# Reordering the expert loop's start-up on the vector engine: first row transposes, gate table and hidden-layer halves, with the gate table moved to another PSUM bank and step

A Trainium2 kernel in raw Bass, reviewed for correctness before it was run.

## The reference

~~~python
import numpy as np
import jax
import jax.numpy as jnp
def _softmax(x, axis=-1):
    return jax.nn.softmax(x, axis=axis)
def _gelu(x):
    return jax.nn.gelu(x, approximate=True)
def _silu(x):
    return jax.nn.silu(x)
def _sigmoid(x):
    return jax.nn.sigmoid(x)
def _layernorm(x, axis=-1, eps=1e-05):
    m = jnp.mean(x, axis=axis, keepdims=True)
    v = jnp.var(x, axis=axis, keepdims=True)
    return (x - m) / jnp.sqrt(v + eps)
def _scatter_add(tgt, idx, src, axis=0):
    return tgt.at[idx].add(src)
def _segment_sum(src, seg, n):
    return jax.ops.segment_sum(src, seg, n)
kernel_name = 'mk_metaformer_d1_conv_nchw1024_r4_504821'
def setup_inputs(seed: int=0):
    np.random.seed(seed)
    _w = jnp.asarray
    def _rec_inputs():
        import jax
        import jax.numpy as jnp
        _gk = jax.random.key(seed)
        x = -0.000125 + 0.9999 * jax.random.normal(jax.random.fold_in(_gk, 1), (8, 256, 16, 16), jnp.float32)
        return x
    x = _rec_inputs()
    def _L0_conv_setup():
        import jax, jax.numpy as jnp
        import numpy as np
        from jax import lax
        GROUPS = 32
        EPS = 1e-05
        def _bilinear_resize(img, oh, ow):
            H, W = (img.shape[-2], img.shape[-1])
            def idx(n_in, n_out):
                x = (jnp.arange(n_out, dtype=jnp.float32) + 0.5) * (n_in / n_out) - 0.5
                x = jnp.clip(x, 0.0, n_in - 1)
                i0 = jnp.floor(x).astype(jnp.int32)
                i1 = jnp.minimum(i0 + 1, n_in - 1)
                return (i0, i1, x - i0)
            r0, r1, tr = idx(H, oh)
            c0, c1, tc = idx(W, ow)
            top = img[..., r0, :]
            bot = img[..., r1, :]
            row = top + (bot - top) * tr[:, None]
            left = row[..., c0]
            right = row[..., c1]
            return left + (right - left) * tc
        key = jax.random.key(seed)
        ks = jax.random.split(key, 12)
        b, c, h, w = (8, 256, 16, 16)
        cg = c // GROUPS
        s = 1.0 / np.sqrt(cg)
        inp = {'x': jax.random.normal(ks[0], (b, c, h, w), jnp.float32), 'w1': jax.random.normal(ks[1], (cg, cg), jnp.float32) * s, 'b1': jax.random.normal(ks[2], (cg,), jnp.float32) * 0.01, 'gn_gamma': jnp.ones((cg,), jnp.float32), 'gn_beta': jnp.zeros((cg,), jnp.float32), 'w_dw': jax.random.normal(ks[3], (cg, 1, 3, 3), jnp.float32) * (1.0 / 3.0), 'b_dw': jax.random.normal(ks[4], (cg,), jnp.float32) * 0.01, 'w_pw': jax.random.normal(ks[5], (cg, cg), jnp.float32) * s, 'b_pw': jax.random.normal(ks[6], (cg,), jnp.float32) * 0.01, 'w_fp': jax.random.normal(ks[7], (cg, cg), jnp.float32) * s, 'b_fp': jax.random.normal(ks[8], (cg,), jnp.float32) * 0.01}
        return inp
    _L0_conv_all = _L0_conv_setup()
    _L0_conv_in = {k: v for k, v in _L0_conv_all.items() if k in ('w1', 'b1', 'gn_gamma', 'gn_beta', 'w_dw', 'b_dw', 'w_pw', 'b_pw', 'w_fp', 'b_fp')}
    del _L0_conv_all
    def _L0_ffn_setup():
        import jax, jax.numpy as jnp
        import numpy as np
        TOP_K = 2
        key = jax.random.key(seed)
        ks = jax.random.split(key, 6)
        B, L, D, E, F = (2, 512, 256, 8, 1024)
        x = jax.random.normal(ks[0], (B, L, D), dtype=jnp.float32)
        Wg = jax.random.normal(ks[1], (D, E), dtype=jnp.float32) * D ** (-0.5)
        W1 = jax.random.normal(ks[2], (E, D, F), dtype=jnp.float32) * D ** (-0.5)
        b1 = jnp.zeros((E, F), dtype=jnp.float32)
        W2 = jax.random.normal(ks[3], (E, F, D), dtype=jnp.float32) * F ** (-0.5)
        b2 = jnp.zeros((E, D), dtype=jnp.float32)
        return {'x': x, 'Wg': Wg, 'W1': W1, 'b1': b1, 'W2': W2, 'b2': b2}
    _L0_ffn_all = _L0_ffn_setup()
    _L0_ffn_in = {k: v for k, v in _L0_ffn_all.items() if k in ('Wg', 'W1', 'b1', 'W2', 'b2')}
    del _L0_ffn_all
    return {'x': x, 'L0_conv_w1': _L0_conv_in['w1'], 'L0_conv_b1': _L0_conv_in['b1'], 'L0_conv_gn_gamma': _L0_conv_in['gn_gamma'], 'L0_conv_gn_beta': _L0_conv_in['gn_beta'], 'L0_conv_w_dw': _L0_conv_in['w_dw'], 'L0_conv_b_dw': _L0_conv_in['b_dw'], 'L0_conv_w_pw': _L0_conv_in['w_pw'], 'L0_conv_b_pw': _L0_conv_in['b_pw'], 'L0_conv_w_fp': _L0_conv_in['w_fp'], 'L0_conv_b_fp': _L0_conv_in['b_fp'], 'L0_ffn_Wg': _L0_ffn_in['Wg'], 'L0_ffn_W1': _L0_ffn_in['W1'], 'L0_ffn_b1': _L0_ffn_in['b1'], 'L0_ffn_W2': _L0_ffn_in['W2'], 'L0_ffn_b2': _L0_ffn_in['b2']}
def reference(x, L0_conv_w1, L0_conv_b1, L0_conv_gn_gamma, L0_conv_gn_beta, L0_conv_w_dw, L0_conv_b_dw, L0_conv_w_pw, L0_conv_b_pw, L0_conv_w_fp, L0_conv_b_fp, L0_ffn_Wg, L0_ffn_W1, L0_ffn_b1, L0_ffn_W2, L0_ffn_b2):
    import jax
    import jax.numpy as jnp
    def _L0_conv_ref(x, w1, b1, gn_gamma, gn_beta, w_dw, b_dw, w_pw, b_pw, w_fp, b_fp):
        import jax, jax.numpy as jnp
        import numpy as np
        from jax import lax
        GROUPS = 32
        EPS = 1e-05
        def _bilinear_resize(img, oh, ow):
            H, W = (img.shape[-2], img.shape[-1])
            def idx(n_in, n_out):
                x = (jnp.arange(n_out, dtype=jnp.float32) + 0.5) * (n_in / n_out) - 0.5
                x = jnp.clip(x, 0.0, n_in - 1)
                i0 = jnp.floor(x).astype(jnp.int32)
                i1 = jnp.minimum(i0 + 1, n_in - 1)
                return (i0, i1, x - i0)
            r0, r1, tr = idx(H, oh)
            c0, c1, tc = idx(W, ow)
            top = img[..., r0, :]
            bot = img[..., r1, :]
            row = top + (bot - top) * tr[:, None]
            left = row[..., c0]
            right = row[..., c1]
            return left + (right - left) * tc
        b, c, h, w = x.shape
        cg = c // GROUPS
        bg = b * GROUPS
        gx = x.reshape(bg, cg, h, w)
        x_h = gx.mean(axis=3, keepdims=True)
        x_w = gx.mean(axis=2, keepdims=True)
        cat = jnp.concatenate([x_h, jnp.transpose(x_w, (0, 1, 3, 2))], axis=2)
        hw = jnp.einsum('oc,bcln->boln', w1, cat) + b1[None, :, None, None]
        xh_g, xw_g = (hw[:, :, :h], hw[:, :, h:])
        gated = gx * jax.nn.sigmoid(xh_g) * jax.nn.sigmoid(jnp.transpose(xw_g, (0, 1, 3, 2)))
        mu = gated.mean(axis=(-2, -1), keepdims=True)
        var = gated.var(axis=(-2, -1), keepdims=True)
        x1 = (gated - mu) / jnp.sqrt(var + EPS) * gn_gamma[None, :, None, None] + gn_beta[None, :, None, None]
        dw = lax.conv_general_dilated(gx, w_dw, window_strides=(1, 1), padding=((1, 1), (1, 1)), feature_group_count=cg, dimension_numbers=('NCHW', 'OIHW', 'NCHW'))
        dw = dw + b_dw[None, :, None, None]
        x2 = jnp.einsum('oc,bchw->bohw', w_pw, dw) + b_pw[None, :, None, None]
        freq_mag = jnp.abs(jnp.fft.rfft2(gx, norm='ortho'))
        fm = freq_mag.mean(axis=-1)
        fmap = _bilinear_resize(fm, h, w)
        freq_feat = fmap[:, None] * w_fp.sum(axis=1)[None, :, None, None] + b_fp[None, :, None, None]
        s1 = jax.nn.softmax(x1.mean(axis=(-2, -1)), axis=-1)
        s2 = jax.nn.softmax(x2.mean(axis=(-2, -1)), axis=-1)
        wts = jnp.einsum('bc,bchw->bhw', s1, x2) + jnp.einsum('bc,bchw->bhw', s2, x1)
        weights = wts[:, None] + freq_feat
        return (gx * jax.nn.sigmoid(weights)).reshape(b, c, h, w)
    def _L0_ffn_ref(x, Wg, W1, b1, W2, b2):
        import jax, jax.numpy as jnp
        import numpy as np
        TOP_K = 2
        b, l, d = x.shape
        E = Wg.shape[1]
        xt = x.reshape(b * l, d)
        N = xt.shape[0]
        S = jax.nn.sigmoid(xt @ Wg)
        G, I = jax.lax.top_k(S, TOP_K)
        h = jax.nn.gelu(jnp.einsum('nd,edf->enf', xt, W1) + b1[:, None, :])
        y = jnp.einsum('enf,efd->end', h, W2) + b2[:, None, :]
        combine = jnp.zeros((N, E), dtype=x.dtype).at[jnp.arange(N)[:, None], I].add(G)
        out = jnp.einsum('ne,end->nd', combine, y)
        return out.reshape(b, l, d)
    def _gn(v, G=32, eps=1e-05):
        B_, C_, H_, W_ = v.shape
        g = v.reshape(B_, G, C_ // G, H_, W_)
        m = jnp.mean(g, axis=(2, 3, 4), keepdims=True)
        s = jnp.var(g, axis=(2, 3, 4), keepdims=True)
        return ((g - m) / jnp.sqrt(s + eps)).reshape(v.shape)
    def _ln_c(v, eps=1e-06):
        m = jnp.mean(v, axis=1, keepdims=True)
        s = jnp.var(v, axis=1, keepdims=True)
        return (v - m) / jnp.sqrt(s + eps)
    def _ln_t(v, eps=1e-05):
        m = jnp.mean(v, axis=-1, keepdims=True)
        s = jnp.var(v, axis=-1, keepdims=True)
        return (v - m) / jnp.sqrt(s + eps)
    def _to_tokens(v):
        B_, C_, H_, W_ = v.shape
        return v.reshape(B_, C_, H_ * W_).transpose(0, 2, 1)
    def _from_tokens(t, like):
        B_, C_, H_, W_ = like.shape
        return t.transpose(0, 2, 1).reshape(B_, C_, H_, W_)
    x = x + _L0_conv_ref(_ln_c(x), L0_conv_w1, L0_conv_b1, L0_conv_gn_gamma, L0_conv_gn_beta, L0_conv_w_dw, L0_conv_b_dw, L0_conv_w_pw, L0_conv_b_pw, L0_conv_w_fp, L0_conv_b_fp)
    t = _to_tokens(x)
    t = t + _L0_ffn_ref(_ln_t(t), L0_ffn_Wg, L0_ffn_W1, L0_ffn_b1, L0_ffn_W2, L0_ffn_b2)
    x = _from_tokens(t, x)
    return x
_drawn_inputs = setup_inputs
def setup_inputs(seed=0):
    import zlib
    import numpy as np
    out = dict(_drawn_inputs(seed))
    spreads = {'L0_conv_gn_gamma': (1.0, 0.2),
     'L0_conv_gn_beta': (0.0, 0.1),
     'L0_ffn_b1': (0.0, 0.1),
     'L0_ffn_b2': (0.0, 0.1)}
    factors = {'L0_conv_b1': 155.131, 'L0_conv_b_dw': 6.02, 'L0_conv_b_pw': 12.567, 'L0_conv_b_fp': 2.799}
    for name, (base, spread) in spreads.items():
        noise = np.random.default_rng([zlib.crc32(name.encode()), seed]).standard_normal(out[name].shape)
        drawn = base * np.exp(spread * noise) if base else spread * noise
        out[name] = jnp.asarray(drawn.astype(out[name].dtype))
    for name, factor in factors.items():
        out[name] = (out[name] * factor).astype(out[name].dtype)
    return out
~~~

## The kernel before

This version passed the check below.

Parts that the change does not touch are left out, as marked.

~~~python
from contextlib import ExitStack
import numpy as np
import concourse.bass as bass
from concourse import mybir
ALU = mybir.AluOpType
ACT = mybir.ActivationFunctionType
AX_X = mybir.AxisListType.X
F32 = mybir.dt.float32
F16 = mybir.dt.float16
I32 = mybir.dt.int32
U32 = mybir.dt.uint32
U8 = mybir.dt.uint8
P = 128
B, C, H, W = 8, 256, 16, 16
PX = H * W
NTOK = B * PX
NBLK = NTOK // P
CG = 8
HALVES = C // P
NT = B * HALVES
PAD = H + 2
KW = W // 2 + 1
NF = H * KW
NMIX = 2 * NF + H + W
TAPS = 3
E, F, TOP_K = 8, 1024, 2
DC, FC = C // P, F // P
SLOTS_MOST = NTOK * TOP_K
TILES = SLOTS_MOST // P + E - 1
TCOL = TILES + 1
TROWS = NTOK + P
EPS_C, EPS_G = 1e-6, 1e-5
XS, WS, HS, GS = 64.0, 256.0, 16.0, 16384.0
LOW = -3e38
PIECE = DC * F
EXPERT = 4 * PIECE
EARLY = 4
FIRST = SLOTS_MOST // P // E
QUARTERS = 4
NQ = E * QUARTERS
QF = F * DC // 2
NSTG = 4
QUARTERS_FIRST = QUARTERS
QUARTERS_AHEAD = QUARTERS
UNROLL = 4
LEAD = 3
NBIAS = 4
SCALES_BEHIND = 5
MULTIPLES = 1.5 * P * 2 ** 23
DVE_GATES = 12
POOL_PADS = 6
TINY = 1e-30
# ... lines 53 to 58 left out
CONST, NCONST = _columns([("ident", P), ("blocks", P), ("resize", H), ("own", CG),
                          ("tiles", TCOL), ("before", E * E), ("steps", NBLK), ("token", NBLK), ("rev", E),
                          ("spare", 1), ("minusrow", 1), ("spread", P), ("dft", DC * NMIX)])
C16, NC16 = _columns([("ident", P), ("earlier", P), ("ones", P), ("bias", P), ("iota", P), ("tiles", TCOL)])
PAR, NPAR = _columns([("w1", CG), ("wpw", CG), ("wdw", 9), ("b1", 1), ("gamma", 1), ("beta", 1),
                      ("bdw", 1), ("bpw", 1), ("bfp", 1), ("betarow", CG), ("wfp", CG * CG),
                      ("bpwrow", P), ("wg", HALVES * E), ("b1e", E * FC)])
def build(nc, x_tok, const, const16, params, w1, w2, b2, out):
    with ExitStack() as ctx:
        def sb(name, shape, dt=F32):
            return ctx.enter_context(nc.sbuf_tensor(name, shape, dt))
        def sem(name):
            return ctx.enter_context(nc.semaphore(name))
        xn_rows = nc.dram_tensor("xn_rows", [TROWS, C], F32, kind="Internal").ap()
# ... lines 73 to 111 left out
        rest = view(1280, NBLK * E).rearrange("p (k e) -> p k e", e=E)
        pay = late[:, 0:2560].bitcast(F16).rearrange("p (q v i) -> p q v i", v=4, i=TCOL)
        xg = view(0, UNROLL * C).rearrange("p (s n) -> p s n", s=UNROLL)
        xT = view(1024, 512, F16).rearrange("p (s n) -> p s n", s=2)
# ... lines 116 to 162 left out
        shift64 = sb("shift64", [P, NBLK])
        place16 = sb("place16", [P, 4, 2, NBLK], F16)
        tok16 = sb("tok16", [P, NBLK], F16)
        texpf = late[:, 2560:2560 + TCOL * E].rearrange("p (i e) -> p i e", e=E)
        texpc = sb("texpc", [P, TCOL])
        texp = sb("texp", [P, TCOL], I32)
        idx = sb("idx", [P, TCOL], I32)
        gates = sb("gates", [P, TCOL])
        found = sb("found", [P, TCOL])
        ps = ctx.enter_context(nc.psum_tensor("ps", [P, 8, 512], F32))
        QB, WB = [6, 7], [0, 1]
# ... lines 174 to 234 left out
        pay_done = sem("pay_done")
        hot_done = sem("hot_done")
        table_mm = sem("table_mm")
        table_done = sem("table_done")
# ... lines 239 to 250 left out
        def quarter(h, part):
# ... lines 252 to 255 left out
            return wt[:, at:at + 2 * QF].rearrange("p (f v d) -> p f v d", v=2, d=C)[:, :, part, :]
        def quarters_at(n):
            if n == 0:
                return range(0)
# ... lines 260 to 275 left out
        def _(sp):
# ... lines 277 to 325 left out
            for i in range(NBIAS):
                biases(i)
            for h in range(NSTG, NSTG + QUARTERS_FIRST):
                load(h)
            for n in range(1, TILES):
                if n + NBIAS - 1 < TILES:
                    biases(n + NBIAS - 1)
                for h in quarters_at(n):
                    if h + NSTG < NQ:
                        load(h + NSTG)
            sp.wait_ge(add_out, 16 * TILES)
        @block.gpsimd
        def _(pool):
# ... lines 339 to 345 left out
            def scales(b):
                at = slice(2 * b, 2 * b + 2)
                pool.wait_ge(var_t, b + 1)
                g.tensor_scalar(shift64[:, at], tmv[:, at, 0], -1.0, None, ALU.mult)
                g.tensor_scalar(trs64[:, at], tmv[:, at, 1], EPS_G, 1.0 / XS ** 2, ALU.add, ALU.mult).then_inc(pool_step, 1)
                pool.wait_ge(pool_step, 2 * b + 1)
# ... lines 352 to 391 left out
            def gather(i):
# ... lines 393 to 395 left out
                nc.gpsimd.indirect_dma_start(
                    out=xg[:, g, :], out_offset=None, in_=xn_rows,
                    in_offset=bass.IndirectOffsetOnAxis(ap=idx[:, i:i + 1].bitcast(U32), axis=0),
                ).then_inc(g_in[g], 16)
            def add(i):
# ... lines 401 to 403 left out
                nc.gpsimd.indirect_dma_start(
                    out=out, out_offset=bass.IndirectOffsetOnAxis(ap=idx[:, i:i + 1].bitcast(U32), axis=0),
                    in_=yb[:, i % 2, :], in_offset=None, compute_op=ALU.add).then_inc(add_out, 16)
            for i in range(LEAD):
                gather(i)
            for i in range(TILES + LEAD):
                if i >= LEAD:
                    add(i - LEAD)
                if i + LEAD < TILES:
                    gather(i + LEAD)
        @block.scalar
        def _(act):
# ... lines 416 to 496 left out
            for b in range(B - SCALES_BEHIND - 1, B):
                rows(b)
            for h in range(QUARTERS_FIRST):
                split_hi(h)
            act.wait_ge(logit_done, 2)
            nc.scalar.activation(sgl[:, :, :], lg[:, :, :], ACT.Sigmoid, scale=1.0 / XS).then_inc(sigl_done, 1)
            nc.scalar.activation(scrap[:, :], eps_c, ACT.Gelu_apprx_tanh)
            turned_hi(0)
            for n in range(TILES):
                s = n % 2
                if n + 1 < TILES:
                    turned_hi(n + 1)
                for h in quarters_at(n):
                    if h == 3 * QUARTERS:
                        act.wait_ge(table_mm, 2)
# ... lines 512 to 522 left out
        def _(pe):
# ... lines 524 to 630 left out
            ones16, before16 = c16[:, C16["ones"]], c16[:, C16["earlier"]]
            selv = sel16[:, :, :].rearrange("p k e -> p (k e)")
            pre = ps[:, 5, 0:(NBLK + 1) * E].rearrange("p (k e) -> p k e", e=E)
            pe.matmul(pre[:, 0:NBLK, :], before16, sel16[:, :, :], start=True, stop=False, skip_group_check=True)
            for k in range(NBLK):
                n = NBLK - k
                m = pe.matmul(pre[:, k + 1:NBLK + 1, :], ones16,
                              sel16[:, k:k + 1, :].broadcast_to([P, n, E]), start=False, stop=(k == NBLK - 1),
                              skip_group_check=True)
            m.then_inc(prefix_mm, 1)
            def table(v, n, bank):
                for k in range(2 * NBLK):
                    if k % NBLK == 0:
                        pe.wait_ge(hot_done, k // NBLK + 1 if v == 1 else 3)
                    m = pe.matmul(ps[:, bank, 0:n * TCOL], hot[:, k, :], pay[:, k, v:v + n, :].rearrange("p v i -> p (v i)"),
                                  start=(k == 0), stop=(k == 2 * NBLK - 1))
                m.then_inc(table_mm, 1)
            table(1, 1, 7)
            for k in range(24):
                pe.matmul(ps[:, 3, :], c16[:, C16["ones"]], c16[:, 0:512], start=True, stop=True)
            pe.wait_ge(table_done, 2)
            def turn(n):
                g = n % UNROLL
                pe.wait_ge(g_in[g], 16 * (n // UNROLL) + 16)
                for c in range(DC):
                    m = pe.transpose(xT_ps[:, c * P:(c + 1) * P], xg[:, g, c * P:(c + 1) * P], ident)
                m.then_inc(xT_mm, 1)
            expert = [pe.alloc_register(f"expert{n}") for n in range(UNROLL)]
            def load_expert(n):
                pe.reg_load(expert[n % UNROLL], texp[0:1, n:n + 1])
            def piece(e, at, n):
                return wbytes[:, bass.ds(e * (2 * EXPERT) + 2 * at, 2 * n)].bitcast(F16)
            def step(n):
                s = n % 2
                one, two = n < TILES, n >= 2
                if n % FIRST == 0 and n < FIRST * E:
                    pe.wait_ge(lo_done, QUARTERS * (n // FIRST) + DC)
                if n % FIRST == 2 and n < FIRST * E:
                    pe.wait_ge(lo_done, QUARTERS * (n // FIRST + 1))
                if one:
                    e1 = pe.snap(expert[n % UNROLL], min_val=0, max_val=E - 1)
                if two:
                    e2 = pe.snap(expert[(n - 2) % UNROLL], min_val=0, max_val=E - 1)
                if one:
                    pe.wait_ge(xT_done, n + 1)
                else:
                    pe.wait_ge(h_done, n - 1)
                for f in range(FC):
                    for c in range(DC if one else 0):
                        pe.lower_ap(piece(e1, c * F + f * P + P - 1, 1))
                        pe.lower_ap(piece(e1, PIECE + c * F + f * P + P - 1, 1))
                    if two:
                        pe.lower_ap(piece(e2, 2 * PIECE + f * 2 * C, 2 * C))
                    for c in range(DC if one else 0):
                        dst = h_ps(s)[:, f * P:(f + 1) * P]
                        hi = piece(e1, c * F + f * P, P)
                        lo = piece(e1, PIECE + c * F + f * P, P)
                        pe.matmul(dst, hi, xT[:, s, c * P:(c + 1) * P], start=(c == 0 and f % 4 == 0), stop=False,
                                  skip_group_check=True)
                        pe.matmul(dst, hi, xT[:, s, (2 + c) * P:(3 + c) * P], start=False, stop=False,
                                  skip_group_check=True)
                        m = pe.matmul(dst, lo, xT[:, s, c * P:(c + 1) * P], start=False, stop=(c == DC - 1),
                                      skip_group_check=True)
                        if (f, c) == (FC - 1, DC - 1):
                            m.then_inc(l1_mm, 1)
                    if two:
                        w = piece(e2, 2 * PIECE + f * 2 * C, 2 * C)
                        hi = piece(e2, 2 * PIECE + f * 2 * C, C)
                        pe.matmul(y_ps(s), hhi[:, s, f * P:(f + 1) * P], w, start=(f == 0), stop=False)
                        m = pe.matmul(y_ps(s)[:, 0:C], hlo[:, s, f * P:(f + 1) * P], hi, start=False,
                                      stop=(f == FC - 1))
                        if f == FC - 1:
                            m.then_inc(l2_mm, 1)
                    if f == 1 and n + 1 < TILES:
                        turn(n + 1)
                    if f == FC // 2 and n + 1 < TILES:
                        load_expert(n + 1)
            turn(0)
            load_expert(0)
            for n in range(TILES + 2):
                if n == 2:
                    table(2, 2, 6)
                step(n)
        @block.vector
        def _(dve):
            v = nc.vector
            steps = [0]
            def link(ins):
                steps[0] += 1
                ins.then_inc(dve_step, 1)
                dve.wait_ge(dve_step, steps[0])
            def split_lo(h):
                dve.wait_ge(hi_done, h + 1)
                v.scalar_tensor_tensor(out=quarter(h, 1), in0=staged(h), scalar=WS, in1=quarter(h, 0),
                                       op0=ALU.mult, op1=ALU.subtract).then_inc(lo_done, 1)
            def diag(dst, row):
                return v.tensor_tensor(out=dst.rearrange("p (g c) -> p g c", c=CG),
                                       in0=cc("blocks").rearrange("p (g c) -> p g c", c=CG),
                                       in1=row.unsqueeze(1).broadcast_to([P, P // CG, CG]), op=ALU.mult)
            v.memset(eps_c, EPS_C)
            v.memset(eps_g, EPS_G).then_inc(eps_set, 1)
            v.memset(ones_row[:, :], 1.0)
            v.memset(w1d[:, :], 1.0 / C).then_inc(small_ready, 1)
            def stats_c(b):
                if b % 2 == 0:
                    dve.wait_ge(x_in[b // 2], 16)
                for k in (2 * b, 2 * b + 1):
                    ins = v.bn_stats(bn6[:, k, :], xt[:, k, :])
                link(ins)
                for k in (2 * b, 2 * b + 1):
                    ins = v.bn_aggr(mv[:, k, :], bn6[:, k, :])
                ins.then_inc(var_c, 1)
            def norm_c(b):
                dve.wait_ge(dev_c, b + 1)
                link(v.reciprocal(rstd[:, 2 * b:2 * b + 2], dev[:, 2 * b:2 * b + 2]))
                for k in (2 * b, 2 * b + 1):
                    ins = v.tensor_scalar(xln_tok[:, k, :], xt[:, k, :], mv[:, k, 0:1], rstd[:, k:k + 1],
                                          ALU.subtract, ALU.mult)
                ins.then_inc(ln_done, 1)
            def power(t):
                dve.wait_ge(sq_done, t + 1)
                if t == 0:
                    dve.wait_ge(spare_set, 32)
                v.scalar_tensor_tensor(out=mag[:, t, :], in0=sq[:, t % 2, 0:NF], scalar=TINY, in1=sq[:, t % 2, NF:2 * NF],
                                       op0=ALU.max, op1=ALU.add).then_inc(mag_done, 1)
            for b in range(2):
                stats_c(b)
            norm_c(0)
            stats_c(2)
            norm_c(1)
            dve.wait_ge(const_in, 48)
            key, key_top = tot[:, 0:E], tot[:, E:2 * E]
            s1row, e1, m1 = prow[:, 0:CG], prow[:, 2 * CG:3 * CG], pcol[:, 0:1]
            link(v.tensor_reduce(out=m1, in_=par[:, PAR["betarow"]], axis=AX_X, op=ALU.max))
            v.tensor_scalar(prow[:, CG:2 * CG], par[:, PAR["betarow"]], m1, None, ALU.subtract).then_inc(exp_in, 1)
            dve.wait_ge(exp_done, 1)
            link(v.tensor_reduce(out=pcol[:, 1:2], in_=e1, axis=AX_X, op=ALU.add))
            link(v.reciprocal(pcol[:, 2:3], pcol[:, 1:2]))
            link(v.tensor_scalar(s1row, e1, pcol[:, 2:3], None, ALU.mult))
            v.tensor_tensor(out=prow[:, 3 * CG:4 * CG], in0=s1row, in1=par[:, PAR["wpw"]], op=ALU.mult)
            link(v.tensor_tensor(out=prow[:, 4 * CG:5 * CG], in0=s1row, in1=cc("own"), op=ALU.mult))
            vcol, s1col = pcol[:, 3:4], pcol[:, 4:5]
            v.tensor_reduce(out=vcol, in_=prow[:, 3 * CG:4 * CG], axis=AX_X, op=ALU.add)
            link(v.tensor_reduce(out=s1col, in_=prow[:, 4 * CG:5 * CG], axis=AX_X, op=ALU.add))
            v.tensor_scalar(pcol[:, 5:14], par[:, PAR["wdw"]], vcol, None, ALU.mult)
            link(v.tensor_scalar(pcol[:, 14:15], vcol, col("bdw"), None, ALU.mult))
            v.scalar_tensor_tensor(out=pcol[:, 15:16], in0=s1col, scalar=col("bpw"), in1=pcol[:, 14:15],
                                   op0=ALU.mult, op1=ALU.add)
            v.memset(tapw, 0.0).then_inc(dve_step, 1)
            steps[0] += 1
            dve.wait_ge(dve_step, steps[0])
            group = cc("blocks")[:, 0:P:CG]
            for k in range(TAPS * TAPS):
                ins = v.tensor_scalar(tapw[:, k % TAPS, k // TAPS * 32:k // TAPS * 32 + P // CG], group,
                                      pcol[:, 5 + k:6 + k], None, ALU.mult)
            ins.then_inc(tapw_done, 1)
            dve.wait_ge(small_mm, 1)
            for a in range(HALVES):
                v.tensor_tensor(out=wgc[:, a, :], in0=par[:, PAR["wg"].start + a * E:PAR["wg"].start + (a + 1) * E],
                                in1=ps[:, 5, 0:E], op=ALU.subtract)
            diag(w1d[:, :], par[:, PAR["w1"]]).then_inc(small_ready, 1)
            diag(wpwd[:, :], par[:, PAR["wpw"]])
# ... lines 793 to 814 left out
            for n, c in ((0, W - 1), (1, 0)):
                v.tensor_copy(q3[:, :, 1, n:n + 1], rc[:, :, H + c:H + c + 1])
                for d, r in ((0, H - 1), (2, 0)):
                    ins = v.tensor_tensor(out=q3[:, :, d, n:n + 1], in0=rc[:, :, H + c:H + c + 1],
                                          in1=xln_pad[:, :, 1 + r, 1 + c:2 + c], op=ALU.subtract)
            link(ins)
            v.tensor_copy(s9[:, :, :, 1], r3[:, :, :])
            v.tensor_tensor(out=s9[:, :, :, 0], in0=r3[:, :, :], in1=q3[:, :, :, 0], op=ALU.subtract)
# ... lines 823 to 855 left out
            for t in range(NT):
                ins = v.bn_aggr(gmv[:, t, :], gbn6[:, t, :])
            ins.then_inc(var_g, 1)
            dve.wait_ge(dev_g, 1)
            link(v.reciprocal(grs[:, :], grs[:, :]))
            v.tensor_scalar(grs[:, :], grs[:, :], col("gamma"), None, ALU.mult)
            dve.wait_ge(small_mm, 3)
            link(v.tensor_copy(s2c[:, :], ps[:, 5, 256:256 + NT]))
            link(v.tensor_tensor(out=coef[:, :], in0=s2c[:, :], in1=grs[:, :], op=ALU.mult))
            link(v.tensor_tensor(out=bterm[:, :], in0=coef[:, :], in1=gmv[:, :, 0], op=ALU.mult))
            link(v.scalar_tensor_tensor(out=bterm[:, :], in0=s2c[:, :], scalar=col("beta"), in1=bterm[:, :],
                                        op0=ALU.mult, op1=ALU.subtract))
            v.tensor_scalar(bterm[:, :], bterm[:, :], pcol[:, 15:16], None, ALU.add).then_inc(small_ready, 1)
            def weigh(t):
                if t >= 4:
                    dve.wait_ge(map_done, t // 2 - 1)
                v.tensor_scalar(coefw[:, t % 4, :], cc("blocks"), coef[:, t:t + 1], None, ALU.mult).then_inc(coef_done, 1)
            dve.wait_ge(dve_step, steps[0])
            for t in range(4):
# ... lines 875 to 878 left out
            dve.wait_ge(small_mm, 4)
            v.tensor_scalar(bias[:, :], ps[:, 5, 288:288 + NT], col("bfp"), None, ALU.add).then_inc(coef_done, 1)
            def apply_gate(t):
                dve.wait_ge(sig_done, t + 1)
# ... lines 883 to 888 left out
            def stats_t(b):
                dve.wait_ge(t_done, b + 1)
                for k in (2 * b, 2 * b + 1):
                    ins = v.bn_stats(bn6[:, k, :], xt[:, k, :])
                link(ins)
                for k in (2 * b, 2 * b + 1):
                    ins = v.bn_aggr(tmv[:, k, :], bn6[:, k, :])
                ins.then_inc(var_t, 1)
            for b in range(B + 2):
                if b < B:
# ... lines 899 to 907 left out
            link(v.tensor_tensor(out=lg[:, :, :], in0=ps[:, 4, 0:NBLK * E].rearrange("p (k e) -> p k e", e=E),
                                 in1=xlg[:, :, :], op=ALU.add))
            spread = lambda x: x.unsqueeze(2).broadcast_to([P, NBLK, E])
            rev = cc("rev").unsqueeze(1).broadcast_to([P, NBLK, E])
            source = lg
            for a in range(TOP_K):
                link(v.tensor_reduce(out=best[:, 0, :], in_=source[:, :, :], axis=AX_X, op=ALU.max))
                link(v.tensor_tensor(out=eq, in0=source[:, :, :], in1=spread(best[:, 0, :]), op=ALU.is_equal))
                link(v.tensor_tensor(out=eq, in0=eq, in1=rev, op=ALU.mult))
                link(v.tensor_reduce(out=best[:, 1, :], in_=eq, axis=AX_X, op=ALU.max))
                link(v.tensor_tensor(out=pick[:, a], in0=rev, in1=spread(best[:, 1, :]), op=ALU.is_equal))
                if a == 0:
                    source = rest
                    v.scalar_tensor_tensor(out=rest[:, :, :], in0=pick[:, 0], scalar=LOW, in1=lg[:, :, :],
                                           op0=ALU.mult, op1=ALU.add).then_inc(logit_done, 1)
                    dve.wait_ge(logit_done, 1)
            v.tensor_tensor(out=sel16[:, :, :], in0=pick[:, 0], in1=pick[:, 1], op=ALU.add).then_inc(sel_done, 1)
            add_x(B - 1)
            stats_t(B - 1)
            dve.wait_ge(prefix_mm, 1)
            over = view(2176, E * NBLK).rearrange("p (e k) -> p e k", k=NBLK)
            link(v.tensor_tensor(out=over, in0=ps[:, 5, NBLK * E:(NBLK + 1) * E].unsqueeze(2).broadcast_to([P, E, NBLK]),
                                 in1=cc("steps").unsqueeze(1).broadcast_to([P, E, NBLK]), op=ALU.is_gt))
            link(v.tensor_reduce(out=tcnt[:, 0, :], in_=over, axis=AX_X, op=ALU.add))
            link(v.scalar_tensor_tensor(out=key, in0=tcnt[:, 0, :], scalar=float(E), in1=cc("rev"),
                                        op0=ALU.mult, op1=ALU.add))
            ahead = bn6[:, :, :].rearrange("p k a -> p (k a)")[:, 0:E * E].rearrange("p (e j) -> p e j", j=E)
            link(v.tensor_tensor(out=ahead, in0=key.unsqueeze(1).broadcast_to([P, E, E]),
                                 in1=key.unsqueeze(2).broadcast_to([P, E, E]), op=ALU.is_gt))
            low = view(2176 + E * NBLK, E * E).rearrange("p (e j) -> p e j", j=E)
            v.max(out=key_top, in_=key).then_inc(dve_step, 1)
            steps[0] += 1
            link(v.scalar_tensor_tensor(out=low, in0=ahead, scalar=float(P),
                                        in1=tcnt[:, 0, :].unsqueeze(1).broadcast_to([P, E, E]), op0=ALU.mult, op1=ALU.mult))
            v.max_index(out=perm[:, :], in_max=key_top, in_values=key).then_inc(perm_done, 1)
            link(v.tensor_reduce(out=tcnt[:, 1, :], in_=low, axis=AX_X, op=ALU.add))
            link(v.tensor_tensor(out=slot[:, :, :], in0=ps[:, 5, 0:NBLK * E].rearrange("p (k e) -> p k e", e=E),
                                 in1=tcnt[:, 1, :].unsqueeze(1).broadcast_to([P, NBLK, E]), op=ALU.add))
            def choose(dst, src):
                link(v.tensor_tensor(out=picked, in0=pick, in1=src.unsqueeze(1).broadcast_to([P, TOP_K, NBLK, E]),
                                     op=ALU.mult))
                link(v.tensor_reduce(out=dst, in_=picked, axis=AX_X, op=ALU.add))
            choose(psum_pick[:, 0], slot[:, :, :])
            near = found[:, 0:2 * NBLK].rearrange("p (a k) -> p a k", a=TOP_K)
            minus_row = gates[:, 0:2 * NBLK].rearrange("p (a k) -> p a k", a=TOP_K)
            link(v.tensor_scalar(near, psum_pick[:, 0], -(P - 1) / 2, MULTIPLES, ALU.add, ALU.add))
            v.tensor_scalar(place16[:, 1], near, MULTIPLES, 1.0 / P, ALU.subtract, ALU.mult)
            link(v.scalar_tensor_tensor(out=minus_row, in0=near, scalar=MULTIPLES, in1=psum_pick[:, 0],
                                        op0=ALU.subtract, op1=ALU.subtract))
            iota16, tiles16 = c16[:, C16["iota"]], c16[:, C16["tiles"]]
            over_tiles = lambda x, n: x.unsqueeze(2).broadcast_to([P, n, TCOL])
            flat = lambda x: x.rearrange("p a k -> p (a k)")
            link(v.tensor_scalar(place16[:, 0], minus_row, -1.0, None, ALU.mult))
            v.tensor_tensor(out=pay[:, :, 0, :], in0=tiles16.unsqueeze(1).broadcast_to([P, 2 * NBLK, TCOL]),
                            in1=over_tiles(flat(place16[:, 1]), 2 * NBLK), op=ALU.is_equal).then_inc(pay_done, 1)
            for a in range(TOP_K):
                half = slice(a * NBLK, (a + 1) * NBLK)
                v.tensor_tensor(out=hot[:, half, :], in0=iota16.unsqueeze(1).broadcast_to([P, NBLK, P]),
                                in1=place16[:, 0, a].unsqueeze(2).broadcast_to([P, NBLK, P]), op=ALU.is_equal)
                dve.wait_ge(pay_done, 1)
                v.tensor_tensor(out=pay[:, half, 1, :], in0=pay[:, half, 0, :], in1=over_tiles(tok16[:, :], NBLK),
                                op=ALU.mult).then_inc(hot_done, 1)
            link(v.scalar_tensor_tensor(out=tcnt[:, 2, :], in0=tcnt[:, 1, :], scalar=1.0 / P, in1=tcnt[:, 0, :],
                                        op0=ALU.mult, op1=ALU.add))
            dve.wait_ge(trs_done, B)
            v.tensor_tensor(out=lg[:, :, :], in0=lg[:, :, :], in1=trs64[:, :].unsqueeze(2).broadcast_to([P, NBLK, E]),
                            op=ALU.mult).then_inc(logit_done, 1)
            dve.wait_ge(table_mm, 1)
            link(v.scalar_tensor_tensor(out=found[:, :], in0=ps[:, 7, 0:TCOL], scalar=0.0,
                                        in1=cc("minusrow").broadcast_to([P, TCOL]), op0=ALU.is_lt, op1=ALU.mult))
            v.scalar_tensor_tensor(out=idx[:, :], in0=ps[:, 7, 0:TCOL], scalar=cc("spare"), in1=found[:, :],
                                   op0=ALU.add, op1=ALU.add).then_inc(table_done, 1)
            link(v.tensor_tensor(out=texpf[:, :, :], in0=cc("tiles").unsqueeze(2).broadcast_to([P, TCOL, E]),
                                 in1=tcnt[:, 2, :].unsqueeze(1).broadcast_to([P, TCOL, E]), op=ALU.is_ge))
            link(v.tensor_reduce(out=texpc[:, :], in_=texpf[:, :, :], axis=AX_X, op=ALU.add))
            v.tensor_scalar(texp[:, :], texpc[:, :], float(E - 1), None, ALU.min).then_inc(table_done, 1)
            def rows_T(n):
                dve.wait_ge(xThi_done, n + 1)
                at = xT[:, n % 2, :]
                v.tensor_tensor(out=at[:, C:2 * C], in0=xT_ps, in1=at[:, 0:C], op=ALU.subtract).then_inc(xT_done, 1)
            for h in range(QUARTERS_FIRST):
                split_lo(h)
            dve.wait_ge(sigl_done, 1)
            choose(psum_pick[:, 1], sgl[:, :, :])
            link(v.tensor_scalar(place16[:, 2], psum_pick[:, 1], GS, None, ALU.mult))
            link(v.scalar_tensor_tensor(out=place16[:, 3], in0=psum_pick[:, 1], scalar=GS, in1=place16[:, 2],
                                        op0=ALU.mult, op1=ALU.subtract))
            rows_T(0)
            for n in (2, 3):
                ins = v.tensor_tensor(out=pay[:, :, n, :], in0=pay[:, :, 0, :], in1=over_tiles(flat(place16[:, n]), 2 * NBLK),
                                      op=ALU.mult)
            ins.then_inc(hot_done, 1)
            def halves(n):
                s = n % 2
                dve.wait_ge(gelu_done, n + 1)
                if n >= 2:
                    dve.wait_ge(l2_mm, n - 1)
                v.tensor_scalar(hhi[:, s, :], hid[:, s, :], HS, None, ALU.mult).then_inc(hhi_done, 1)
                dve.wait_ge(hhi_done, n + 1)
                v.scalar_tensor_tensor(out=hlo[:, s, :], in0=hid[:, s, :], scalar=HS, in1=hhi[:, s, :],
                                       op0=ALU.mult, op1=ALU.subtract).then_inc(h_done, 1)
            def scaled(n):
                s = n % 2
                dve.wait_ge(l2_mm, n + 1)
                dve.wait_ge(bias_in[n % NBIAS], 32 * (n // NBIAS + 1))
                if n >= 2:
                    dve.wait_ge(add_out, 16 * n - 16)
                v.scalar_tensor_tensor(out=yb[:, s, :], in0=b2t[:, n % NBIAS, :], scalar=WS * HS, in1=y_ps(s)[:, C:2 * C],
                                       op0=ALU.mult, op1=ALU.add).then_inc(ylo_done, 1)
                dve.wait_ge(ylo_done, n + 1)
                v.tensor_tensor_reduce(out=yb[:, s, :], in0=y_ps(s)[:, 0:C], in1=yb[:, s, :], scale=gates[:, n:n + 1],
                                       scalar=0.0, op0=ALU.add, op1=ALU.add, accum_out=s2c[:, 0:1]).then_inc(y_done, 1)
            for n in range(TILES + 2):
                if n == 2:
                    dve.wait_ge(table_mm, 2)
                    unscale = 1.0 / (GS * WS * HS)
                    link(v.tensor_scalar(gates[:, :], ps[:, 6, 0:TCOL], unscale, None, ALU.mult))
                    link(v.scalar_tensor_tensor(out=gates[:, :], in0=ps[:, 6, TCOL:2 * TCOL], scalar=unscale,
                                                in1=gates[:, :], op0=ALU.mult, op1=ALU.add))
                if 1 <= n <= TILES:
                    halves(n - 1)
                if n + 1 < TILES:
                    rows_T(n + 1)
                for h in quarters_at(n):
                    split_lo(h)
                if n >= 2:
                    scaled(n - 2)
def _constants():
    p = np.arange(P)
    c = np.zeros((P, NCONST), np.float32)
    c[:, CONST["ident"]] = np.eye(P)
    c[:, CONST["blocks"]] = p[:, None] // CG == p[None, :] // CG
    pos = np.clip((np.arange(H) + 0.5) * (CG / H) - 0.5, 0, CG - 1)
    lo = np.floor(pos).astype(int)
    resize = np.zeros((CG, H))
    np.add.at(resize, (lo, np.arange(H)), 1 - (pos - lo))
    np.add.at(resize, (np.minimum(lo + 1, CG - 1), np.arange(H)), pos - lo)
    c[:, CONST["resize"]] = resize[p % CG] / KW
    c[:, CONST["own"]] = p[:, None] % CG == np.arange(CG)
    c[:, CONST["tiles"]] = np.arange(TCOL)
    c[:, CONST["before"]] = (np.arange(E)[None, :] < np.arange(E)[:, None]).ravel()
    c[:, CONST["steps"]] = P * np.arange(NBLK)
    c[:, CONST["token"]] = P * np.arange(NBLK)[None, :] + p[:, None] - NTOK
    c[:, CONST["rev"]] = E - np.arange(E)
    c[:, CONST["minusrow"]] = -p[:, None]
    c[:, CONST["spare"]] = NTOK + p[:, None]
    c[:, CONST["spread"]] = p[:, None] % 32 == p[None, :] // CG
    px = np.arange(PX)
    n = np.arange(NF)
    turns = (np.outer(px // W, n // KW) % H) / H + (np.outer(px % W, n % KW) % W) / W
    quarter = np.round(turns * 4 * 4).astype(int) % 16
    cos = np.cos(2 * np.pi * np.arange(16) / 16)
    cos[[4, 12]] = 0
    dft = np.concatenate([cos[quarter], cos[(quarter - 4) % 16]], 1) / np.sqrt(PX)
    dft = np.concatenate([dft, px[:, None] // W == np.arange(H), px[:, None] % W == np.arange(W)], 1)
    c[:, CONST["dft"]] = dft.reshape(DC, P, NMIX).transpose(1, 0, 2).reshape(P, -1)
    h = np.zeros((P, NC16), np.float16)
    h[:, C16["ident"]] = np.eye(P)
    h[:, C16["earlier"]] = p[:, None] < p[None, :]
    h[:, C16["ones"]] = 1
    h[[0, 32], C16["bias"]] = HS
    h[:, C16["iota"]] = p[None, :]
    h[:, C16["tiles"]] = np.arange(TCOL)
    return c, h
def kernel(**inputs):
    import concourse.bacc as bacc
    from concourse.bass_utils import run_bass_kernel_spmd
    a = {k: np.asarray(v) for k, v in inputs.items()}
    g = {k[len("L0_conv_"):]: v for k, v in a.items() if k.startswith("L0_conv_")}
    f = {k[len("L0_ffn_"):]: v for k, v in a.items() if k.startswith("L0_ffn_")}
    n = P // CG
    par = np.zeros((P, NPAR), np.float32)
    par[:, PAR["w1"]] = np.tile(g["w1"].T, (n, 1))
    par[:, PAR["wpw"]] = np.tile(g["w_pw"].T, (n, 1))
    par[:, PAR["wdw"]] = np.tile(g["w_dw"].reshape(CG, 9), (n, 1))
    for name, key in (("b1", "b1"), ("gamma", "gn_gamma"), ("beta", "gn_beta"), ("bdw", "b_dw"), ("bpw", "b_pw"), ("bfp", "b_fp")):
        par[:, PAR[name]] = np.tile(g[key][:, None], (n, 1))
    par[:, PAR["betarow"]] = g["gn_beta"][None, :]
    par[:, PAR["wfp"]] = g["w_fp"].reshape(1, -1)
    par[:, PAR["bpwrow"]] = np.tile(g["b_pw"], n)[None, :]
    par[:, PAR["wg"]] = f["Wg"].reshape(HALVES, P, E).transpose(1, 0, 2).reshape(P, -1)
    par[:, PAR["b1e"]] = f["b1"].reshape(E, FC, P).transpose(2, 0, 1).reshape(P, -1)
    const, const16 = _constants()
    x = a["x"]
    arrays = {
        "x_tok": np.ascontiguousarray(x.reshape(B, C, PX).transpose(0, 2, 1).reshape(NTOK, C)),
        "const": const, "const16": const16, "params": par,
        "w1": np.ascontiguousarray(f["W1"]), "w2": np.ascontiguousarray(f["W2"]),
        "b2": np.ascontiguousarray(f["b2"].reshape(1, -1)),
    }
    nc = bacc.Bacc("TRN2", target_bir_lowering=False, num_devices=1)
    aps = [nc.dram_tensor(k, v.shape, mybir.dt.from_np(v.dtype), kind="ExternalInput").ap() for k, v in arrays.items()]
    out = nc.dram_tensor("out", (TROWS, C), F32, kind="ExternalOutput").ap()
    build(nc, *aps, out)
    r = run_bass_kernel_spmd(nc, [arrays], core_ids=[0])
    got = np.asarray(r.results[0]["out"])[:NTOK]
    return np.ascontiguousarray(got.reshape(B, PX, C).transpose(0, 2, 1)).reshape(B, C, H, W)
~~~

## The change

The change shortens the start of the mixture-of-experts loop. The low halves of the first three transposed token tiles are produced as early as their inputs allow, interleaved with the last weight split and the gate selection, so the tensor engine can begin its first steps without waiting for the gate payload. The gate payload is built after the first hidden tile is split. The gate table matmul moves from before step 2 to before step 3 and into bank 7, and the vector engine unscales the gates just before the first `scaled`.

~~~diff
--- before.py
+++ after.py
@@ -707,10 +707,10 @@
                         load_expert(n + 1)
             turn(0)
             load_expert(0)
             for n in range(TILES + 2):
-                if n == 2:
-                    table(2, 2, 6)
+                if n == 3:
+                    table(2, 2, 7)
                 step(n)
         @block.vector
         def _(dve):
             v = nc.vector
@@ -984,20 +984,24 @@
             def rows_T(n):
                 dve.wait_ge(xThi_done, n + 1)
                 at = xT[:, n % 2, :]
                 v.tensor_tensor(out=at[:, C:2 * C], in0=xT_ps, in1=at[:, 0:C], op=ALU.subtract).then_inc(xT_done, 1)
-            for h in range(QUARTERS_FIRST):
+            def gate_pay():
+                for n in (2, 3):
+                    ins = v.tensor_tensor(out=pay[:, :, n, :], in0=pay[:, :, 0, :],
+                                          in1=over_tiles(flat(place16[:, n]), 2 * NBLK), op=ALU.mult)
+                ins.then_inc(hot_done, 1)
+            for h in range(QUARTERS_FIRST - 1):
                 split_lo(h)
+            rows_T(0)
+            split_lo(QUARTERS_FIRST - 1)
             dve.wait_ge(sigl_done, 1)
             choose(psum_pick[:, 1], sgl[:, :, :])
+            rows_T(1)
             link(v.tensor_scalar(place16[:, 2], psum_pick[:, 1], GS, None, ALU.mult))
             link(v.scalar_tensor_tensor(out=place16[:, 3], in0=psum_pick[:, 1], scalar=GS, in1=place16[:, 2],
                                         op0=ALU.mult, op1=ALU.subtract))
-            rows_T(0)
-            for n in (2, 3):
-                ins = v.tensor_tensor(out=pay[:, :, n, :], in0=pay[:, :, 0, :], in1=over_tiles(flat(place16[:, n]), 2 * NBLK),
-                                      op=ALU.mult)
-            ins.then_inc(hot_done, 1)
+            rows_T(2)
             def halves(n):
                 s = n % 2
                 dve.wait_ge(gelu_done, n + 1)
                 if n >= 2:
@@ -1016,21 +1020,23 @@
                                        op0=ALU.mult, op1=ALU.add).then_inc(ylo_done, 1)
                 dve.wait_ge(ylo_done, n + 1)
                 v.tensor_tensor_reduce(out=yb[:, s, :], in0=y_ps(s)[:, 0:C], in1=yb[:, s, :], scale=gates[:, n:n + 1],
                                        scalar=0.0, op0=ALU.add, op1=ALU.add, accum_out=s2c[:, 0:1]).then_inc(y_done, 1)
-            for n in range(TILES + 2):
+            for n in range(1, TILES + 2):
+                if n <= TILES:
+                    halves(n - 1)
+                if n == 1:
+                    gate_pay()
+                if 2 <= n < TILES - 1:
+                    rows_T(n + 1)
+                for h in quarters_at(n):
+                    split_lo(h)
                 if n == 2:
                     dve.wait_ge(table_mm, 2)
                     unscale = 1.0 / (GS * WS * HS)
-                    link(v.tensor_scalar(gates[:, :], ps[:, 6, 0:TCOL], unscale, None, ALU.mult))
-                    link(v.scalar_tensor_tensor(out=gates[:, :], in0=ps[:, 6, TCOL:2 * TCOL], scalar=unscale,
+                    link(v.tensor_scalar(gates[:, :], ps[:, 7, 0:TCOL], unscale, None, ALU.mult))
+                    link(v.scalar_tensor_tensor(out=gates[:, :], in0=ps[:, 7, TCOL:2 * TCOL], scalar=unscale,
                                                 in1=gates[:, :], op0=ALU.mult, op1=ALU.add))
-                if 1 <= n <= TILES:
-                    halves(n - 1)
-                if n + 1 < TILES:
-                    rows_T(n + 1)
-                for h in quarters_at(n):
-                    split_lo(h)
                 if n >= 2:
                     scaled(n - 2)
 def _constants():
     p = np.arange(P)
~~~

## The check

The check is the build for the chip, then a run in the instruction-level simulator with its race detector on. The run must end, and the outputs must be finite and agree with the reference within bounds. The ways it can end:

A. it passes
B. a data race: two accesses to the same memory (SBUF, PSUM or DRAM) that nothing orders, a PSUM bank conflict among them
C. a semaphore race: a wait that different increments can meet, or an increment or clear that is not ordered with a wait and can change what the wait sees
D. deadlock or hang: instructions wait on each other for ever, whether the build finds the cycle, the simulator stops, or the run times out
E. NaN or inf turns up in an output or on the way
F. wrong values: finite, but they differ from the reference by more than the check allows
G. a read of memory that was never written or still holds another tile's data, or an access out of bounds
H. the build refuses the kernel: no space, an operand or instruction that the hardware rules do not allow, or a check of the builder such as low-precision accumulation
I. the chip stops the program with an error

## The review, before the run

Constants: `TILES` = 32 + 8 - 1 = 39 and `FIRST` = 4. PE runs `step(0)` to `step(40)`. Second-layer work starts at `step(2)` with tile 0.

**`hhi`/`hlo`, DVE writes against PE reads (least trusted).** `step(n)` with `two` reads `hhi[:, s, ...]` and `hlo[:, s, ...]` of tile n-2. It waits on `h_done` only when `one` is false. For n < 39 the sole cover is `pe.wait_ge(xT_done, n + 1)`, which works only if DVE issues `halves(n-2)` before `rows_T(n)`.
- Old order: trip n=1 ran `halves(0)` then `rows_T(2)`, so `xT_done >= 3` implied that tile 0's halves were written.
- New order: `rows_T(0)`, `rows_T(1)` and `rows_T(2)` all precede the loop, and `halves(0)` is the loop's first call. `xT_done` reaches 3 before `halves(0)` is issued.

Other PE waits before that read:
- `lo_done >= 4` at n=2 is met by `split_lo(3)`, which is also before `halves(0)`.
- `hot_done >= 3` used to be taken in `table` before step 2. It now comes after `halves(0)` on DVE, but PE takes it only before step 3.
- `turn(3)` waits on `g_in[3]`, a gather, and sits after f=0's second-layer read.

So nothing orders PE's read of `hhi[:, 0, 0:P]` and `hlo[:, 0, 0:P]` in `step(2)` after DVE's writes.

The timing is tight too. After `xT_done` = 3, PE needs only six 128-column matmuls, about 0.35 µs warm, before reading `hhi`. DVE must process 1024 elements for `hhi`, wait on `hhi_done`, then process 1024 more for `hlo`. The `hlo` write is probably still outstanding. A happens-before detector reports this whatever the timing. Stale or NaN contents would be a later symptom.

From `step(3)` on, the rule holds again: `rows_T(3)` follows `halves(1)` in trip n=2, and later trips keep that order.

**Gate table in PSUM.** Bank 7 previously held `table(1, 1, 7)`. PE waits `table_done >= 2` before continuing, so those reads are finished. The gates are now read after `rows_T(3)`, so `step(3)` may run while DVE reads bank 7. That is safe only if bank 7 is neither `xT_ps` nor part of an `h_ps` nor a `y_ps`. Those definitions are not shown. A clash there would also be a race.

**`h_ps`.** `step(2)` rewrites `h_ps(0)`. `rows_T(2)` waits for `xThi_done` 3, and ACT issues `turned_hi(2)` after tile 0's Gelu. Safe on the visible loop order.

**`xT` and `xT_ps`.** `turn(n+1)` follows `xT_done >= n+1`, so the previous `rows_T` has read the bank. Rewriting the low half of slot 0 follows `turned_hi(2)`, which follows step 0's first-layer work. Safe.

**Deadlock.** `rows_T(1)` needs `turn(1)` in step 0, which needs `xT_done` 1 and `lo_done` 2, both already issued. `rows_T(2)` needs `turn(2)` in step 1 and tile 0's Gelu, neither of which needs `halves(0)`. The table needs `gate_pay`, which needs `gelu_done` 1. DVE's `table_mm >= 2` needs PE past step 2, whose `xT_done >= 3` is already met. No cycle.

**Counts.** `rows_T` covers 0, 1, 2, then 3..38: 39 in all. `halves` covers 0..38 and `scaled` 0..38. `quarters_at(0)` is empty, so starting the loop at 1 loses nothing. `hot_done` still totals 3 and `table_mm` 2.

**Payload.** `gate_pay` reads `place16[:, 2]` and `place16[:, 3]` after linked writes. ACT still waits `table_mm >= 2` at `h == 3 * QUARTERS`, later than the table. Safe.

**Numerics and build.** The arithmetic, shapes and dtypes are unchanged. Gates are unscaled with links before `scaled(0)`.

Chances: A 4%, B 86%, C 1%, D 1%, E 2%, F 2%, G 3%, H 1%, I 0%.
Forecast: B.

## The result

The version produced NaN or inf.

~~~text
NonfiniteError: fb has 249 nan elements, 1.519775390625%
~~~

## The repair

A later version passed the same check. Against the failing version:

~~~diff
--- before.py
+++ after.py
@@ -665,18 +665,20 @@
                 one, two = n < TILES, n >= 2
                 if n % FIRST == 0 and n < FIRST * E:
                     pe.wait_ge(lo_done, QUARTERS * (n // FIRST) + DC)
                 if n % FIRST == 2 and n < FIRST * E:
                     pe.wait_ge(lo_done, QUARTERS * (n // FIRST + 1))
                 if one:
                     e1 = pe.snap(expert[n % UNROLL], min_val=0, max_val=E - 1)
                 if two:
                     e2 = pe.snap(expert[(n - 2) % UNROLL], min_val=0, max_val=E - 1)
+                if n == 2:
+                    pe.wait_ge(h_done, 1)
                 if one:
                     pe.wait_ge(xT_done, n + 1)
                 else:
                     pe.wait_ge(h_done, n - 1)
                 for f in range(FC):
                     for c in range(DC if one else 0):
                         pe.lower_ap(piece(e1, c * F + f * P + P - 1, 1))
                         pe.lower_ap(piece(e1, PIECE + c * F + f * P + P - 1, 1))
                     if two:
~~~

## Why

**The fault.** In `step(2)` the tensor engine multiplies with `hhi[:, s, f * P:(f + 1) * P]` and `hlo[:, s, f * P:(f + 1) * P]` of tile 0. No wait on the failing path orders those reads after the vector engine's `halves(0)`. `step` waits on `h_done` only in its `else` branch, when there is no first-layer work. For n = 2 the last wait before the first of those reads is `pe.wait_ge(xT_done, n + 1)`, that is `xT_done >= 3`.

Before the change this wait also covered the hidden tile. The vector engine ran `halves(0)` and then `rows_T(2)` in trip n = 1, so the third `xT_done` increment came after both writes. The change issues `rows_T(0)`, `rows_T(1)` and `rows_T(2)` ahead of the loop and `halves(0)` as the loop's first call. `xT_done` can now reach 3 before `halves(0)` starts.

The other waits do not help. `lo_done >= 4` is met by `split_lo(QUARTERS_FIRST - 1)`, also issued before the loop. `hot_done >= 3` now follows `halves(0)`, because `gate_pay` does, but the tensor engine takes it in `table(2, 2, 7)` before step 3.

**The message.** 249 elements at 1.519775390625% make 16384, which is 128 × 128. That is the size of one `hhi` or `hlo` slice. The `xT` slices and first-layer weight pieces have the same size, so it is the repair, not the count, that singles out the hidden tile. The share also fits fp16 reads of bytes left by fp32 data. Half of the fp16 elements would be the low halves of fp32 words. If those bits are spread evenly, about 1 in 32 has an all-ones fp16 exponent, nearly always a NaN. The high half has that exponent only for enormous fp32 values. That gives 1/64, or 256 of 16384, against 249 seen. A read of memory never written would end as G, so stale fp32 contents fit better.

**The repair.** The added lines are `if n == 2:` and `pe.wait_ge(h_done, 1)`. The first `h_done` increment comes from the `hlo` write of `halves(0)`. That write itself follows `dve.wait_ge(hhi_done, n + 1)`, so both halves are finished. This is a cure, because it orders the reads after the writes.

It adds no cycle on the visible code, and the repaired run ended. `halves(0)` waits on `gelu_done` 1, which comes from step 0's first layer. The vector engine's earlier calls, `rows_T(2)` the last of them, need the tensor engine no further than `turn(2)` in step 1.

One step is enough. `rows_T(n)` for n from 3 to 38 is issued in trip n - 1, after `halves(n - 2)`, so `xT_done` covers the hidden tile again. Steps 39 and 40 wait on `h_done` directly.

The repaired version keeps bank 7, the table before step 3, `gate_pay` in trip 1 and the later unscaling, and it passes. The arithmetic of the gates and the choice of bank are therefore not at fault. Moving the table did remove one possible cover. With it left before step 2, `hot_done >= 3` would have followed `halves(0)` (not run).

**Not settled.** `fb` is not identified, so the slice may be `hhi` or `hlo`. The declarations of both are left out, so the earlier owner of the bytes is inferred. Whether the race detector would also have objected is not shown.

## On a chip

Yes, very probably: the engines run in parallel and are ordered only through semaphores, so the tensor engine could multiply stale `hhi` or `hlo` and the wrong or NaN result of tile 0 would be added into `out`. This rests on the code and on the Trainium skill's architecture overview, which calls unsynchronised access to the same memory a real hazard; no chip run is shown.

## The review in hindsight

The review found the cause. It showed that `xT_done >= 3` no longer implies `halves(0)`, closed the `lo_done` and `hot_done` alternatives, and stated that later steps regain the order. The repair's `pe.wait_ge(h_done, 1)` at n = 2 is placed exactly there.

It chose another letter: B at 86% and E at 2%. The step that went wrong is "A happens-before detector reports this whatever the timing. Stale or NaN contents would be a later symptom." The order of the reports was assumed.

Its own timing pointed the other way. It put the tensor engine's read at about six matmuls after the wait and the `hlo` write as "probably still outstanding". If the read runs first, bad contents are met at the read, while the conflicting write is still to come. What the slot holds at that moment was not considered, though the declarations left out would be needed to settle it. Leftover fp32 bytes read as fp16 give about one NaN in 64 if their low bits are spread evenly. Over a 128 × 128 slice such leftover bytes would make a NaN almost certain.

Its doubt about bank 7 was fair with the definitions left out; the passing repair keeps that bank.

## What to carry to other kernels

When a change moves a producer's calls relative to one another, list every consumer wait that relied on their old order. A semaphore for one product often stands in for another product issued earlier on the same engine. Check the start-up trips by themselves, since here the steady-state order held from step 3 on and only step 2 lost its cover. When an unordered read probably runs before its write, ask what bytes lie there: in this run the failure surfaced as NaN, not as a race report.
